# A change to a kernel

A Trainium2 kernel in raw Bass. Each change is traced through the code before it is run; then its result is given, and at the end why.

## The inputs

The reference program's inputs, by name, type and shape:

~~~text
L0_attn_input_: float32 [4, 512, 256]
L0_attn_in_proj_w: float32 [2112, 256]
L0_attn_conv1d_weight: float32 [1536, 1, 4]
L0_attn_conv1d_bias: float32 [1536]
L0_attn_z_bias: float32 [512]
L0_attn_D: float32 [64]
L0_attn_out_proj_w: float32 [256, 512]
L0_ffn_Wg1: float32 [8, 256]
L0_ffn_Wg2: float32 [8, 8]
L0_ffn_Wup: float32 [8, 128, 256]
L0_ffn_bup: float32 [8, 128]
L0_ffn_Wdown: float32 [8, 256, 128]
L0_ffn_bdown: float32 [8, 256]
L0_c: float32 [4, 256]
L0_wmod: float32 [256, 1536]
~~~

## The kernel

This version passes the check below. Parts that the changes do not touch are left out, as marked.

~~~python
from contextlib import ExitStack
import concourse.bass as bass
from concourse import mybir
P = 128
BATCH, SEQ, DM = 4, 512, 256
DI, N_HEAD, HEAD, N_GRP, D_STATE = 512, 64, 8, 8, 64
KSIZE = 4
CHUNK = 64
N_EXP, D_EXP = 8, 128
TOK = BATCH * SEQ
N_TILE = TOK // P
TPB = SEQ // P
KD = DM // P
CT_ = DI // P
N_PROJ = 4 * CT_
N_CONV = 3 * CT_
N_IN = 4 * DI + N_HEAD
EPS = 1e-5
RANGE = 60.0
G_BANK = 2
WARM_UP = 4
WARM_BANK = 7
ROW_0_ORDER = (0, 1, 2, 3, 12, 13, 4, 5, 6, 7, 8, 9, 10, 11, 14, 15)
LEVELS = 8
N_SPARSE = 3
PICKS = 2
REGION = N_SPARSE * SEQ
N_PAIR_TILE = (PICKS * REGION + N_EXP * (P - 1)) // P
N_SLOT = N_EXP * REGION
QUAD = 4
N_QUAD = -(-N_PAIR_TILE // QUAD)
RING = 8
PAIR_W = KD * D_EXP + DM
F32 = mybir.dt.float32
BF16 = mybir.dt.bfloat16
I32 = mybir.dt.int32
U32 = mybir.dt.uint32
ALU = mybir.AluOpType
ACT = mybir.ActivationFunctionType
AX = mybir.AxisListType
C_ID, C_ONE, C_TRI, C_RANK = 0, P, 2 * P, 2 * P + CHUNK
C_ALL = C_RANK + N_EXP * N_EXP
R_TRI = 0
R_THR = P
R_INC = R_THR + REGION // P
R_BASE = R_INC + N_EXP * N_EXP
R_TAU = R_BASE + N_EXP
R_EXP = R_TAU + N_PAIR_TILE
R_ALL = R_EXP + N_EXP
E_MID, E_AB, E_BH, E_AL = 0, P, 2 * P, 3 * P
E_ALL = 4 * P
S_CB = N_CONV * KSIZE
S_ZB = S_CB + N_CONV
S_D = S_ZB + CT_
S_ALL = S_D + N_HEAD
MOD_TILES = ((0, 2 * KD), (2 * KD, 6 * KD))
def program_order():
    def proj(b, *tiles):
        return [("proj", b, m) for m in tiles]
    z_tiles = range(N_CONV, N_PROJ)
    steps = [("ln1", 0), ("mod", 0), ("ln1", 1), *proj(0, 0), ("ln1", 2), *proj(0, 1), ("ln1", 3),
             ("dt", 0), *proj(0, 2), ("dt", 1), ("abs", 0), ("abs", 1), *proj(0, 3), ("exp", 0), ("exp", 1),
             *proj(0, z_tiles[0]), ("mod", 1), *proj(0, z_tiles[1]), ("log", 0), ("log", 1), *proj(0, 4),
             ("factors", 0), ("factors", 1), *proj(0, 5), ("decays",), ("flag",), *proj(0, 6), *proj(0, 7),
             ("diag", 0), *proj(0, 8), ("gates", 0), *proj(0, 9), *proj(0, 10), *proj(0, 11),
             *proj(0, z_tiles[2]), ("d_dt", 0), *proj(0, z_tiles[3])]
    pair_work = pair_steps()
    for slot in range(BATCH):
        nxt = [("proj", slot + 1, m) for m in range(N_CONV)] if slot + 1 < BATCH else []
        z_own = [("proj", slot, m) for m in z_tiles] if slot else []
        for i in range(TPB):
            prev = (slot, i - 1) if i else (slot - 1, TPB - 1)
            gap = 0
            for kind in ("tr", "", "bt", "z", "", "state", "", "out", "", "norm", "y", ""):
                if not kind:
                    steps += filling(slot, GAPS[slot][i][gap], nxt, z_own, pair_work)
                    gap += 1
                elif kind in ("z", "out", "norm"):
                    if prev[0] >= 0:
                        steps.append((kind,) + prev)
                else:
                    steps.append((kind, slot, i))
                if (slot, i, kind) == (0, 2, "y"):
                    steps.append(("d_dt", 1))
                if i == 0 and kind == "y":
                    steps.append(("fold_out", slot))
                if i == TPB - 1 and kind == "state":
                    steps.append(("diag", slot + 1))
                if i == TPB - 1 and kind == "norm":
                    steps.append(("gates", slot + 1))
    b, i = BATCH - 1, TPB - 1
    combs = [("comb", r, t) for r in range(N_SPARSE) for t in range(TPB)]
    steps += [("z", b, i), *take(pair_work), ("out", b, i), *take(pair_work, 2), ("norm", b, i), *take(pair_work, 3),
              ("hid", b), *take(pair_work, 2), ("gate1", b), *take(pair_work, 3), ("gate2", b), *take(pair_work, 5),
              ("score", b), ("fold_down", b), *take(pair_work, 3), ("spread", b), *take(pair_work, len(pair_work))]
    for e in range(N_EXP):
        steps.append(("up", b, e))
        if e:
            steps.append(("bc", b, e - 1))
            steps += take(combs, e > 4)
    steps += [("bc", b, N_EXP - 1), *take(combs, 2)]
    for i in range(TPB):
        steps += [("down", b, i), *take(combs, 2)]
    return steps
def pair_steps():
    def part(kind, q):
        if not 0 <= q < N_QUAD:
            return []
        return [(kind, q)] if kind == "gt" else [(kind, q, h) for h in range(2)]
    return [s for q in range(N_QUAD + 1) for s in part("gt", q) + part("gu", q - 1) + part("gd", q - 1)]
def take(steps, count=1):
    return [steps.pop(0) for _ in range(min(int(count), len(steps)))]
GAPS_FULL = (("p", "z", "z", "z", "z hdiag"),
             ("hid p", "p hmod", "p gate1 fold_bdn", "p", "gate2"),
             ("p", "score p", "p spread", "p rank", ""),
             ("p", "bias0 p", "p scat", "bias1", ""))
GAPS = ((("p", "p", "", "p", "hdiag"),
         ("p", "p hmod", "", "p", ""),
         ("p", "p", "", "p", ""),
         ("p", "p", "p", "", "")),
        GAPS_FULL, GAPS_FULL,
        (("z", "z", "z", "z", "hid gate1"),
         ("fold_bdn gate2", "", "score", "spread rank", "plan scat"),
         ("bias0", "bias1 plan2", "", "G", "G"),
         ("G G", "G G", "G G", "G G", "G G")))
def filling(slot, words, nxt, z_own, pair_work):
    out = []
    for word in words.split():
        if word in ("p", "z", "G"):
            out += take({"p": nxt, "z": z_own, "G": pair_work}[word])
        elif word in ("hdiag", "hmod"):
            out.append((word, slot))
        elif word in ("plan", "plan2"):
            out.append((word,))
        elif word[:-1] == "bias":
            out.append(("bias", slot - 1, int(word[-1])))
        else:
            out.append((word, slot - 1))
    return out
def bank_jobs(step, tail):
    kind = step[0]
    ffn = [7, 2, 0, 1, 3, 4, 5, 6] if tail else [7, 2]
    if kind == "mod":
        return {step: (7, 2)[step[1]]}
    if kind == "ln1":
        return {("hT", step[1], k): 2 + 2 * (step[1] % 2) + k for k in range(KD)}
    if kind == "dt":
# ... lines 148 to 152 left out
    if kind == "flag":
        return {"flag": 7}
    if kind == "proj":
        m = step[2]
        if step[1] == 0:
            n = ROW_0_ORDER.index(m)
            return {step: n % 2 if n < 8 else (0, 1, 6)[n % 3]}
        if step[1] == 1 and m < N_CONV:
            return {step: (0, 1, 7)[m % 3] if m < N_CONV - 1 else 0}
        return {step: m % 2 if m < N_CONV else (m + 1) % 2}
    if kind == "gates":
        return {step: 7}
    if kind == "tr":
        return {("xt",) + step[1:]: 2, ("cb", 0) + step[1:]: 3, ("cb", 1) + step[1:]: 4}
    if kind == "bt":
        return {step: 2}
    if kind == "state":
        jobs = {("st", 0) + step[1:]: 3, ("st", 1) + step[1:]: 4}
        if step[2] == TPB - 1:
# ... lines 172 to 181 left out
    if kind in ("gate1", "gate2"):
# ... lines 183 to 187 left out
    if kind in ("hmod", "plan", "bias"):
# ... lines 189 to 192 left out
    if kind in ("gu", "gd"):
# ... lines 194 to 201 left out
def adaln_block(nc, x_d, cT_d, wmod_d, win_d, small_d, wo_d, wg1_d, wg2_d,
                wup_d, bup_d, wdn_d, bdn_d, pairw_d, const_d, route_d, early_d, sel_d, gen_d, out_d, xs_d, ys_d):
    STEPS = program_order()
    tail_from = max(n for n, s in enumerate(STEPS) if s[0] in ("out", "norm"))
    bank_of, use_no, used = {}, {}, [0] * 8
    for n, step in enumerate(STEPS):
        for job, bank in bank_jobs(step, n > tail_from).items():
# ... lines 209 to 211 left out
    for n, step in enumerate(STEPS):
        for job, bank in bank_jobs(step, n > tail_from).items():
# ... lines 214 to 217 left out
    with ExitStack() as ctx:
        def sb(name, shape, dt=F32):
            return ctx.enter_context(nc.sbuf_tensor(name, shape, dt))
        def sem(name):
            return ctx.enter_context(nc.semaphore(name))
        ps = ctx.enter_context(nc.psum_tensor("ps", [P, 8, 512], F32))
# ... lines 224 to 241 left out
        half = sb("half", [P, 1])
        csb = sb("csb", [P, KD, BATCH])
        csil = sb("csil", [P, KD, BATCH])
        modT = sb("modT", [P, 6 * KD, BATCH])
        gates = sb("gates", [P, 1 + BATCH, DM])
        zrow = sb("zrow", [P, DM])
        dg = sb("dg", [P, 2, KD, P])
        hm = sb("hm", [P, 2, DM])
        gsg = sb("gsg", [P, 2, KD, BATCH])
        hT = sb("hT", [P, KD, TOK])
        x1 = sb("x1", [P, 2, TPB, DM])
# ... lines 253 to 295 left out
        ms = sb("ms", [P, N_SPARSE * PICKS * TPB, N_EXP])
        slot = sb("slot", [P, N_SPARSE * PICKS * TPB])
        sloti = sb("sloti", [P, N_SPARSE * PICKS * TPB], U32)
        s01 = sb("s01", [P, N_SPARSE * PICKS * TPB])
# ... lines 300 to 311 left out
        g_fac = sb("g_fac", [P, 2, N_HEAD])
        g_xs = sb("g_xs", [P, DI])
        g_st = sb("g_st", [P, 4 * CHUNK])
        g_dec = sb("g_dec", [P, N_HEAD // 2])
# ... lines 316 to 348 left out
        def x1_pair(b, h):
            if b < 2:
                return x1[:, b, 2 * h:2 * h + 2, :].rearrange("p i d -> p (i d)")
            return hT[:, h, (b - 2) * SEQ:(b - 1) * SEQ]
        def x1_tile(b, i):
            return x1_pair(b, i // 2)[:, i % 2 * DM:(i % 2 + 1) * DM]
        ld_x = [sem(f"ld_x{b}") for b in range(BATCH)]
        names = ["cst", "c", "wmod0", "wmod1", "win_x", "win_bc", "win_z", "win_dt", "early", "small", "wup", "ffn", "route"]
        ld = {n: sem("ld_" + n) for n in names}
        ld_wo = sem("ld_wo")
        ld_wd = sem("ld_wd")
        ld_bd = sem("ld_bd")
        ld_res = [sem(f"ld_res{b}") for b in range(BATCH)]
        ld_xg = [sem(f"ld_xg{r}") for r in range(RING)]
        ld_wt = [sem(f"ld_wt{r}") for r in range(RING)]
# ... lines 364 to 393 left out
        mod_ready = sem("mod_ready")
# ... lines 395 to 451 left out
        def bank(job):
            return ps[:, bank_of[job], :]
        def wait_bank(eng, job):
            eng.wait_ge(full[bank_of[job]], use_no[job] + 1)
        def done(eng, kind, tiles):
            if tiles > 0:
                where = divmod(tiles - 1, TPB)
                wait_bank(eng, (kind, 1) + where if kind == "y" else (kind,) + where)
        def halves(h):
            return slice(512 * h, 512 * h + 512)
        def tile_no(b, i):
            return b * TPB + i
        def quad_tiles(q, h=None):
            lo, hi = (QUAD * q, QUAD * (q + 1)) if h is None else (QUAD * q + 2 * h, QUAD * q + 2 * h + 2)
            return range(lo, min(hi, N_PAIR_TILE))
        def routed(t, b, k, i):
            n = (b * PICKS + k) * TPB + i
            return t[:, n:n + 1]
        def chunks_before(b, i):
            return b * (2 * TPB - 1) + 2 * i
        def releases():
            when = {("mod", 0): (mod_ready, 1), ("mod", 1): (mod_ready, 3), "flag": (flag_ready, 1)}
            for b in range(BATCH):
                for k in range(KD):
                    when["hT", b, k] = (hT_ready, KD * b + k + 1)
                    when["hid", b, k] = (hid_ready, KD * b + k + 1)
                for m in range(N_PROJ):
                    when["proj", b, m] = ((taps, 3 * (N_CONV * b + m + 1)) if m < N_CONV
                                          else (sz_ready, CT_ * b + m - N_CONV + 1))
                when["gate1", b] = (th_ready, b + 1)
# ... lines 482 to 491 left out
                for i in range(TPB):
# ... lines 493 to 498 left out
                    for a in range(2):
                        when["cb", a, b, i] = (gm_ready, 2 * n + a + 1)
                        when["st", a, b, i] = (st_ready, chunks_before(b, i) + a + 1)
                        when["y", a, b, i] = (ytok_ready, 2 * n + a + 1)
            for b in range(BATCH + 1):
                when["gates", b] = (gates_ready, b + 1)
            for h in range(2):
                when["dt", h] = (relu_ready, h + 1)
# ... lines 507 to 518 left out
        before = {}
        for job in bank_of:
            for other in bank_of:
                if bank_of[other] == bank_of[job] and use_no[other] == use_no[job] - 1:
                    before[job] = other
        def wait_bank_free(pe, job):
            if job in before:
                pe.wait_ge(*when_read[before[job]])
        G_PRE = {"pe": 1, "act": 0, "dve": 2}
        G_LEVEL = {"pe": 5, "act": 1, "dve": 7}
        G_FIRST = {"pe": 2, "act": 3, "dve": 2}
        G_OTHER = {"pe": 4, "act": 3, "dve": 7}
        def g_before(engine, n):
            rows, i = divmod(n, TPB)
            tiles_first = rows + (1 if i else 0)
            return (n * (G_PRE[engine] + LEVELS * G_LEVEL[engine]) + tiles_first * G_FIRST[engine]
                    + (n - tiles_first) * G_OTHER[engine])
        g_bank = ps[:, G_BANK, :]
        def general_pe(pe, b, i):
            n = tile_no(b, i)
            p0, a0, d0 = (g_before(e, n) for e in ("pe", "act", "dve"))
            tok = slice(i * P, (i + 1) * P)
            pe.wait_ge(*when_read[g_after[b, i]])
            for j in range(CT_):
# ... lines 543 to 545 left out
            with pe.Fori(0, LEVELS) as lv:
                pe.wait_ge(g_dve, d + lv * G_LEVEL["dve"])
                pe.wait_ge(g_table, 16 * ((LEVELS + 1) * n + 1) + 16 * lv)
                for w in range(2):
                    ins = pe.matmul(g_bank[:, w * N_HEAD:(w + 1) * N_HEAD], g_tab[:, w, :], dt[:, n, :],
                                    start=True, stop=True)
                ins.then_inc(g_pe, 1)
                pe.wait_ge(g_act, a + 1 + lv * G_LEVEL["act"])
                for par in range(2):
                    if par:
                        pe.wait_ge(g_dve, d + 4 + lv * G_LEVEL["dve"])
                    rows = slice(64 * par, 64 * par + 64)
                    for j in range(CT_):
                        ins = pe.matmul(g_bank[:, j * P:(j + 1) * P], conv[rows, b % 2, CT_ + j, tok],
                                        conv[rows, b % 2, 2 * CT_ + j, tok], start=True, stop=True)
                    ins.then_inc(g_pe, 1)
                    pe.wait_ge(g_dve, d + 2 + 3 * par + lv * G_LEVEL["dve"])
                    for j in range(CT_):
                        g = 2 * j + par
                        ins = pe.matmul(g_bank[:, j * 64:(j + 1) * 64], g_gm(n)[:, j * P:(j + 1) * P],
                                        g_xs[:, g * 64:(g + 1) * 64], start=True, stop=True)
                    ins.then_inc(g_pe, 1)
            p, a, d = (p + LEVELS * G_LEVEL["pe"], a + LEVELS * G_LEVEL["act"], d + LEVELS * G_LEVEL["dve"])
            pe.wait_ge(g_dve, d)
            pe.wait_ge(g_table, 16 * (LEVELS + 1) * (n + 1))
            for w in range(3):
                ins = pe.matmul(g_bank[:, w * N_HEAD:(w + 1) * N_HEAD], g_tab[:, w, :], dt[:, n, :],
                                start=True, stop=True)
            ins.then_inc(g_pe, 1)
            pe.wait_ge(g_act, a + 3)
            pe.wait_ge(g_dve, d + 1)
            if i:
                for par in range(2):
                    if par:
                        pe.wait_ge(g_dve, d + 3)
                    rows = slice(64 * par, 64 * par + 64)
                    for j in range(CT_):
                        ins = pe.matmul(g_bank[:, j * 64:(j + 1) * 64], conv[rows, b % 2, 2 * CT_ + j, tok],
                                        g_st[rows, j * 64:(j + 1) * 64], start=True, stop=True)
                    ins.then_inc(g_pe, 1)
                pe.wait_ge(g_dve, d + 5)
            for g in range(N_GRP):
                j, par = g // 2, g % 2
                ins = pe.matmul(ps[64 * par:64 * par + 64, G_BANK, j * 64:(j + 1) * 64],
                                btok[:, n % 2, g * 64:(g + 1) * 64], g_xs[:, g * 64:(g + 1) * 64],
                                start=True, stop=True)
            ins.then_inc(g_pe, 1)
            pe.wait_ge(g_dve, g_before("dve", n + 1))
        def general_act(act, b, i):
# ... lines 595 to 610 left out
            for par in range(2):
                rows = slice(64 * par, 64 * par + 64)
                src = ps[rows, G_BANK, 2 * N_HEAD:3 * N_HEAD].rearrange("p (j a h) -> p a j h", a=2, h=8)[:, par]
                act.activation(g_dec[rows, :].rearrange("p (j h) -> p j h", h=8), src, ACT.Exp,
                               scale=-1.0).then_inc(g_act, 1)
            act.preload_act_table(ACT.Silu)
            act.wait_ge(g_dve, g_before("dve", n + 1))
        def general_dve(dve, b, i):
# ... lines 619 to 622 left out
            def scaled(w):
                return g_fac[:, w, :, None].to_broadcast([P, N_HEAD, HEAD])
            def add_y(par, count):
                yv = y.rearrange("p (j a h d) -> p a j h d", a=2, h=8, d=HEAD)[:, par]
                u = g_fac[:, 1, :].rearrange("p (j a h) -> p a j h", a=2, h=8)[:, par]
                part = scr[:, 0, :].rearrange("p (j h d) -> p j h d", h=8, d=HEAD)
                dve.tensor_tensor(part, g_bank[:, 0:256].rearrange("p (j h d) -> p j h d", h=8, d=HEAD),
                                  u[:, :, :, None].to_broadcast([P, CT_, 8, HEAD]), ALU.mult).then_inc(g_dve, 1)
                dve.wait_ge(g_dve, count + 1)
                y3 = y.rearrange("p (j a c) -> p a j c", a=2, c=64)[:, par]
                dve.tensor_tensor(y3, y3, scr[:, 0, :].rearrange("p (j c) -> p j c", c=64),
                                  ALU.add).then_inc(g_dve, 1)
# ... lines 635 to 640 left out
            with dve.Fori(0, LEVELS) as lv:
                ld_, lp = lv * G_LEVEL["dve"], lv * G_LEVEL["pe"]
                dve.wait_ge(g_dve, d + ld_)
                dve.wait_ge(g_act, a + 1 + lv * G_LEVEL["act"])
                dve.tensor_tensor(g_xs[:, :].rearrange("p (h d) -> p h d", d=HEAD),
                                  xraw.rearrange("p (h d) -> p h d", d=HEAD), scaled(0),
                                  ALU.mult).then_inc(g_dve, 1)
# ... lines 648 to 656 left out
            dve.wait_ge(g_dve, d)
            dve.tensor_tensor(g_xs[:, :].rearrange("p (h d) -> p h d", d=HEAD),
                              xraw.rearrange("p (h d) -> p h d", d=HEAD), scaled(0), ALU.mult).then_inc(g_dve, 1)
            if i:
# ... lines 661 to 673 left out
        def g_gm(n):
            return gm[:, n % 2].rearrange("p a c -> p (a c)")
# ... lines 676 to 678 left out
        def _(sp):
# ... lines 680 to 683 left out
            def load_row(b):
                sp.dma_start(xin[:, b * TPB:(b + 1) * TPB, :], xr[b]).then_inc(ld_x[b], 16)
            def load_win(name, lo, hi):
                sp.dma_start(win[:, :, lo:hi], win_r[:, :, lo:hi]).then_inc(ld[name], 16)
# ... lines 688 to 711 left out
            def load_rows(q):
                if q >= 2:
                    wait_bank(sp, ("gt", q - 2, KD - 1))
                for t in quad_tiles(q):
                    row = sp.value_load(tab[0:1, 0, t:t + 1])
                    sp.dma_start(xg[:, t % RING, :], xs_d[bass.ds(row, P), :]).then_inc(ld_xg[t % RING], 16)
            def load_weights(q, h):
                if q >= 2:
                    wait_bank(sp, ("gd", q - 2, h))
                for t in quad_tiles(q, h):
                    e = sp.value_load(tab[0:1, 1, t:t + 1])
                    sp.dma_start(wt[:, t % RING, :], pairw_d[bass.ds(e, 1)].rearrange("o p w -> (o p) w")
                                 ).then_inc(ld_wt[t % RING], 16)
            def store_pairs(q, h):
                tiles = quad_tiles(q, h)
                n = 2 * q + h
                sp.wait_ge(ysb_ready, n + 1)
                sp.dma_start(ys_d.rearrange("(t p) d -> p t d", p=P)[:, tiles[0]:tiles[-1] + 1, :],
                             ysb[:, n % 2, 0:len(tiles) * DM].rearrange("p (t d) -> p t d", d=DM)
                             ).then_inc(stored_pair[n % 2], 16)
            def store_sparse(n):
                sp.wait_ge(comb_done, n + 1)
                b, i = divmod(n, TPB)
                sp.dma_start(outr[b][:, i, :], x1_tile(b, i)).then_inc(stored[0], 16)
            sp.dma_start(wog[:, :, :], wo_r).then_inc(ld_wo, 16)
            for b in range(2):
                sp.dma_start(x1[:, b], xr[b]).then_inc(ld_res[b], 16)
            for b in range(1, BATCH):
                done(sp, "out", TPB * b)
                sp.dma_start(wog[:, :, :], wo_r).then_inc(ld_wo, 16)
                if b + 1 < BATCH:
                    wait_bank(sp, ("gate1", b - 1))
                    for h in range(2):
                        sp.dma_start(x1_pair(b + 1, h).rearrange("p (i d) -> p i d", d=DM),
                                     xr[b + 1][:, 2 * h:2 * h + 2, :]).then_inc(ld_res[b + 1], 16)
            wait_bank(sp, ("proj", BATCH - 1, N_PROJ - 1))
            sp.dma_start(wup, wup_d.rearrange("(k p) n -> p k n", p=P)).then_inc(ld["wup"], 16)
            sp.dma_start(wdg, wdn_d.rearrange("e p n -> p e n")).then_inc(ld_wd, 16)
# ... lines 750 to 764 left out
            for i in range(TPB):
                sp.wait_ge(x2_ready, i + 1)
                sp.dma_start(outr[BATCH - 1][:, i, :], x1_tile(BATCH - 1, i)).then_inc(stored[1], 16)
            sp.wait_ge(stored[0], 16 * N_SPARSE * TPB)
            sp.wait_ge(stored[1], 16 * TPB)
        @block.gpsimd
        def _(pool):
            chain = [0]
            def link(ins):
                chain[0] += 1
                ins.then_inc(pool_chain, 1)
                pool.wait_ge(pool_chain, chain[0])
            def rstd(n):
                pool.wait_ge(var_ready, n + 1)
                link(pool.tensor_scalar(rst[:, n % 2], mv[:, n % 2, 1:2], EPS, None, ALU.add))
                pool.tensor_tensor(rst[:, n % 2], rst[:, n % 2], half[:, 0:1], ALU.pow).then_inc(rstd_ready, 1)
            def scaled_row(m):
                b, i = divmod(m, TPB)
                pool.wait_ge(xn_ready, N_TILE + m + 1)
                pool.wait_ge(hm_ready, b + 1)
                if i == 0 and b >= 2:
                    pool.wait_ge(scattered, 16 * PICKS * TPB * (b - 1))
                r = hb[:, b % 2, i, :]
                link(pool.tensor_tensor(r, xn[:, m % 4, :], hm[:, 0, :], ALU.mult))
                pool.tensor_tensor(r, r, hm[:, 1, :], ALU.add).then_inc(hb_ready, 1)
            def fold_bias(b):
                pool.wait_ge(ld["ffn"], 64)
                pool.wait_ge(gates_ready, b + 2)
                if b >= 2:
                    wait_bank(pool, ("bias", b - 2, 1))
                pool.tensor_tensor(bdg[:, b % 2, :], bdn[:, :], gates[0:N_EXP, b + 1, :],
                                   ALU.mult).then_inc(bdg_ready, 1)
            pool.memset(half[:, :], -0.5).then_inc(consts_made, 1)
            pool.wait_ge(consts_made, 1)
            for step in STEPS:
# ... lines 800 to 848 left out
                elif kind == "fold_out":
                    b = step[1]
                    pool.wait_ge(gates_ready, b + 1)
                    pool.wait_ge(ld_wo, 16 * (b + 1))
                    pool.tensor_tensor(wog[:, :, :], wog[:, :, :], gates[:, 0:1, :].to_broadcast([P, CT_, DM]),
                                       ALU.mult).then_inc(wog_ready, 1)
                elif kind == "y":
# ... lines 856 to 872 left out
                elif kind == "fold_down":
                    b = step[1]
                    pool.wait_ge(ld_wd, 16)
                    pool.wait_ge(gates_ready, b + 2)
                    pool.tensor_tensor(wdg, wdg, gates[:, b + 1:b + 2, :].to_broadcast([P, N_EXP, DM]),
                                       ALU.mult).then_inc(wdg_ready, 1)
                    fold_bias(b)
# ... lines 880 to 893 left out
        def _(act):
            pending = []
            hold_silu = False
            def silu_conv():
                b, m = pending.pop(0)
                act.wait_ge(taps, 3 * (N_CONV * b + m + 1))
                dst = conv[:, b % 2, m, :]
                act.activation(dst, dst, ACT.Silu).then_inc(silu_done, 1)
# ... lines 902 to 904 left out
            for step in STEPS:
                kind = step[0]
                if kind == "ln1":
                    b = step[1]
                    act.wait_ge(mod_ready, 2)
                    for k in range(KD):
                        wait_bank(act, ("hT", b, k))
                        act.activation(hT[:, k, b * SEQ:(b + 1) * SEQ], bank(("hT", b, k)), ACT.Identity,
                                       bias=modT[:, k, b:b + 1],
                                       scale=modT[:, KD + k, b:b + 1]).then_inc(hT_ready, 1)
                elif kind == "mod" and step[1] == 1:
                    act.wait_ge(ld["cst"], 16)
                    act.wait_ge(ld["early"], 32)
# ... lines 918 to 923 left out
                elif kind == "exp":
                    h = step[1]
                    hold_silu = True
                    act.wait_ge(abs_ready, h + 1)
                    act.activation(sp_t[:, halves(h)], sp_t[:, halves(h)], ACT.Exp,
# ... lines 929 to 943 left out
                elif kind == "decays":
                    for n in range(4):
# ... lines 946 to 948 left out
                        for par in range(2):
                            rows = slice(64 * par, 64 * par + 64)
                            src = ps[rows, bank_of[("D", n)], 0:cnt * N_HEAD].rearrange(
                                "p (i j a h) -> p i j a h", j=CT_, a=2, h=8)[:, :, :, par, :]
                            dst = dec[rows, 8 * h:8 * h + cnt, which, :].rearrange("p i (j h) -> p i j h", h=8)
                            ins = act.activation(dst, src, ACT.Exp, scale=-1.0)
                            ins.then_inc(dec_ready, 1)
                elif kind == "proj":
                    b, m = step[1:]
                    wait_bank(act, step)
# ... lines 959 to 972 left out
                    else:
                        if m == N_CONV and b:
                            act.wait_ge(yT_ready, TPB * b)
                        act.activation(sz[:, m - N_CONV, :], bank(step), ACT.Silu,
                                       bias=zb[:, m - N_CONV:m - N_CONV + 1]).then_inc(sz_ready, 1)
                    while pending and not hold_silu:
                        silu_conv()
                    if m < N_CONV:
                        pending.append((b, m))
                elif kind == "gates":
                    b = step[1]
                    wait_bank(act, step)
                    act.wait_ge(wog_ready, b)
                    src = bank(step).rearrange("p (a d) -> p a d", a=2)
                    if b == 0:
                        act.activation(gates[:, 0, :], src[:, 0], ACT.Copy).then_inc(gates_ready, 1)
                    elif b == BATCH:
                        act.activation(gates[:, b, :], src[:, 1], ACT.Copy).then_inc(gates_ready, 1)
                    else:
                        act.activation(gates[:, 0:b + 1:b, :], src, ACT.Copy).then_inc(gates_ready, 1)
                elif kind == "hmod":
                    b = step[1]
# ... lines 995 to 1005 left out
                elif kind == "gu":
# ... lines 1007 to 1011 left out
                    for t in quad_tiles(q, h):
                        cols, own = (slice(t % n * P, (t % n + 1) * P) for n in (QUAD, 2))
                        act.activation(hq[:, q % 2, cols], bank(step)[:, own], ACT.Silu,
                                       bias=bupt[:, t:t + 1]).then_inc(hq_ready, 1)
                elif kind == "tr":
                    b, i = step[1:]
                    n = tile_no(b, i)
                    while i == 0 and pending:
                        silu_conv()
                    wait_bank(act, ("xt", b, i))
# ... lines 1022 to 1078 left out
        def _(dve):
            chain = [0]
            def link(ins):
                chain[0] += 1
                ins.then_inc(dve_chain, 1)
                dve.wait_ge(dve_chain, chain[0])
            def stats(src, n):
                if n >= 2:
                    dve.wait_ge(xn_ready, n - 1)
                link(dve.bn_stats(bns[:, n % 2, :], src))
                dve.bn_aggr(mv[:, n % 2, :], bns[:, n % 2, :]).then_inc(var_ready, 1)
            def row_stats(b):
                dve.wait_ge(ld_x[b], 16)
                for i in range(TPB):
                    chain[0] += 1
                    dve.bn_stats(bns1[:, b % 2, i, :], xin[:, tile_no(b, i), :]).then_inc(dve_chain, 1)
                for i in range(TPB):
                    dve.wait_ge(dve_chain, chain[0] - TPB + 1 + i)
                    dve.bn_aggr(mv1[:, tile_no(b, i), :], bns1[:, b % 2, i, :]).then_inc(var_ready, 1)
            def normalize(src, n):
# ... lines 1099 to 1107 left out
                if n >= 4:
# ... lines 1109 to 1111 left out
                    else:
                        wait_bank(dve, ("hT", group, 1) if group < BATCH else ("hid", group - BATCH, 1))
                dve.tensor_scalar(xn[:, n % 4, :], src, mean, rstd,
                                  ALU.subtract, ALU.mult).then_inc(xn_ready, 1)
            def of_row(t, b):
                return t[:, b * PICKS * TPB:(b + 1) * PICKS * TPB]
            def picked(b, by_expert, out):
                m = of_row(ms, b)
                link(dve.tensor_tensor(m.rearrange("p (k i) e -> p k i e", k=PICKS), m01[:, b],
                                       by_expert[:, None, :, :].to_broadcast([P, PICKS, TPB, N_EXP]), ALU.mult))
                return dve.tensor_reduce(of_row(out, b), m, AX.X, ALU.add)
            out_of_range = [None]
            pending = []
            def older_taps():
                b, m = pending.pop()
                c = N_CONV * b + m
                dve.wait_ge(tap0, c + 1)
                for s in range(1, KSIZE):
                    if s > 1:
                        dve.wait_ge(taps, 3 * c + s - 1)
                    dst = conv[:, b % 2, m, s:SEQ]
                    dve.scalar_tensor_tensor(
                        out=dst, in0=bank(("proj", b, m))[:, 0:SEQ - s], scalar=cw[:, m, KSIZE - 1 - s:KSIZE - s],
                        in1=dst, op0=ALU.mult, op1=ALU.add).then_inc(taps, 1)
            dve.memset(g_xs[:, :], 0.0).then_inc(zeros_made, 1)
            dve.memset(zrow[:, :], 0.0).then_inc(zrow_made, 1)
            dve.memset(macc[:, 0, :], 0.0).then_inc(macc_ready, 1)
            row_stats(0)
            for step in STEPS:
                kind = step[0]
                if pending and (kind == "proj" or kind == "tr" and step[2] == 0):
                    older_taps()
                due = bool(pending)
                if kind == "mod":
                    half_no = step[1]
                    wait_bank(dve, step)
                    lo, hi = MOD_TILES[half_no]
                    dve.tensor_copy(modT[:, lo:hi, :].rearrange("p m b -> p (m b)"),
                                    bank(step)[:, lo * BATCH:hi * BATCH]).then_inc(mod_ready, 1)
                    dve.wait_ge(mod_ready, 2 * half_no + 1)
                    which = (1, 4)[half_no]
                    m = modT[:, which * KD:(which + 1) * KD, :]
                    dve.tensor_scalar(m, m, 1.0, None, ALU.add).then_inc(mod_ready, 1)
                elif kind == "ln1":
                    b = step[1]
                    for i in range(TPB):
                        n = tile_no(b, i)
                        normalize(xin[:, n, :], n)
                    if b + 1 < BATCH:
                        row_stats(b + 1)
                elif kind == "exp":
# ... lines 1163 to 1169 left out
                    dve.scalar_tensor_tensor(out=sp_m[:, s], in0=bank(("dt", h)), scalar=0.0, in1=sp_m[:, s],
                                             op0=ALU.max, op1=ALU.subtract).then_inc(relu_ready, 1)
                elif kind == "log":
                    h = step[1]
                    dve.wait_ge(ln_ready, h + 1)
# ... lines 1175 to 1188 left out
                elif kind == "diag":
# ... lines 1190 to 1193 left out
                    for a, (which, row) in enumerate(((2, b), (5, b - 1))):
                        if not 0 <= row < BATCH:
                            continue
                        for k in range(KD):
                            dve.tensor_scalar(scr[:, a, k * P:(k + 1) * P], ident,
                                              modT[:, which * KD + k, row:row + 1], None,
                                              ALU.mult).then_inc(diag_ready, 1)
                elif kind == "gates":
                    wait_bank(dve, step)
                elif kind == "hdiag":
# ... lines 1204 to 1217 left out
                elif kind == "d_dt":
                    h = step[1]
                    dve.wait_ge(dt_ready, h + 1)
                    dve.reciprocal(fq_f[:, halves(h)], dt_f[:, halves(h)]).then_inc(inverse_ready, 1)
                elif kind == "proj" and step[2] < N_CONV:
                    pending.append(step[1:])
                elif kind == "tr":
                    b, i = step[1:]
# ... lines 1226 to 1228 left out
                    for par in range(2):
                        job = ("cb", par, b, i)
                        wait_bank(dve, job)
                        dve.tensor_tensor(
# ... lines 1233 to 1235 left out
                            ALU.mult).then_inc(gm_ready, 1)
                elif kind == "state":
                    b, i = step[1:]
                    n = tile_no(b, i)
                    for c in range(2):
# ... lines 1241 to 1250 left out
                        dve.wait_ge(dec_ready, 8)
                        if i == 0 and c == 0:
                            dve.tensor_tensor(new, pst.rearrange("p (h d) -> p h d", d=HEAD), d,
                                              ALU.mult).then_inc(st_ready, 1)
# ... lines 1255 to 1288 left out
                elif kind == "out":
# ... lines 1290 to 1296 left out
                    stats(r, N_TILE + n)
                elif kind == "norm":
                    b, i = step[1:]
                    normalize(x1_tile(b, i), N_TILE + tile_no(b, i))
# ... lines 1301 to 1345 left out
                elif kind == "rank":
# ... lines 1347 to 1351 left out
                    dve.wait_ge(slotf_ready, b + 1)
                    link(picked(b, slf, slot))
                    dve.tensor_copy(of_row(sloti, b), of_row(slot, b)).then_inc(slot_ready, 1)
                    link(dve.tensor_reduce(mrow[:, :], mk[:, :, :].rearrange("p i e -> p e i"), AX.X, ALU.add))
                    dve.tensor_tensor(macc[:, b + 1, :], macc[:, b, :], mrow[:, :], ALU.add).then_inc(macc_ready, 1)
# ... lines 1357 to 1384 left out
                elif kind == "plan2":
# ... lines 1386 to 1393 left out
                    link(dve.tensor_reduce(ysl[:, :], ms[:, :, :], AX.X, ALU.add))
                    dve.tensor_tensor(ysloti[:, :], ysl[:, :], slot[:, :], ALU.add).then_inc(yslot_ready, 1)
                elif kind == "bias":
                    b, h = step[1:]
# ... lines 1398 to 1409 left out
                elif kind == "comb":
# ... lines 1411 to 1418 left out
                    link(dve.scalar_tensor_tensor(out=y0, in0=y1, scalar=routed(s01, b, 1, i), in1=y0,
                                                  op0=ALU.mult, op1=ALU.add))
                    link(dve.tensor_tensor(y0, y0, gates[:, 1 + b, :], ALU.mult))
                    dve.tensor_tensor(r, r, y0, ALU.add).then_inc(comb_done, 1)
                elif kind == "bc":
# ... lines 1424 to 1427 left out
                elif kind == "down":
# ... lines 1429 to 1433 left out
                    dve.tensor_tensor(r, bank(step)[:, 0:DM], r, ALU.add).then_inc(x2_ready, 1)
                if due and pending:
                    older_taps()
        @block.tensor
        def _(pe):
            def tile_cols(i):
                return slice(i * P, (i + 1) * P)
            def transpose_norm(b, name):
                first = 0 if name == "hT" else N_TILE
# ... lines 1443 to 1454 left out
            def to_tokens(job, base):
                b, i = job[1:]
                wait_bank_free(pe, job)
                for j in range(CT_):
                    ins = pe.transpose(bank(job)[:, tile_cols(j)], conv[:, b % 2, base + j, tile_cols(i)], ident)
                ins.then_inc(full[bank_of[job]], 1)
            out_of_range = [None]
            pe.wait_ge(zeros_made, 1)
            for _ in range(WARM_UP):
                ins = pe.matmul(ps[:, WARM_BANK, :], g_xs[:, 0:P], g_xs[:, :], start=True, stop=True)
            ins.then_inc(warmed, 1)
            pe.wait_ge(warmed, 1)
            pe.wait_ge(ld["cst"], 16)
            for step in STEPS:
                kind = step[0]
                if kind == "mod":
                    pe.wait_ge(ld[("wmod0", "wmod1")[step[1]]], 16)
                    pe.wait_ge(csil_ready, 1)
                    wait_bank_free(pe, step)
                    for m in range(*MOD_TILES[step[1]]):
                        for k in range(KD):
                            ins = pe.matmul(bank(step)[:, m * BATCH:(m + 1) * BATCH], wmod[:, k, m * P:(m + 1) * P],
                                            csil[:, k, :], start=(k == 0), stop=(k == KD - 1))
                    ins.then_inc(full[bank_of[step]], 1)
                elif kind == "ln1":
                    transpose_norm(step[1], "hT")
                elif kind == "dt":
# ... lines 1482 to 1487 left out
                        pe.wait_ge(hT_ready, KD * (n // TPB + 1))
                        for k in range(KD):
                            ins = pe.matmul(bank(job)[:, i * N_HEAD:(i + 1) * N_HEAD], hT[:, k, tile_cols(n)],
                                            win[:, k, 4 * DI:N_IN], start=(k == 0), stop=(k == KD - 1))
                    ins.then_inc(full[bank_of[job]], 1)
                elif kind == "factors":
                    h = step[1]
                    job = ("E", h)
                    pe.wait_ge(dt_ready, h + 1)
                    pe.wait_ge(ld["early"], 32)
                    wait_bank_free(pe, job)
                    pe.matmul(bank(job), early[:, E_MID:E_MID + P], dt_f[:, 512 * h:512 * h + 512],
                              start=True, stop=True).then_inc(full[bank_of[job]], 1)
                elif kind == "decays":
                    pe.wait_ge(dt_ready, 2)
                    for n in range(4):
                        job = ("D", n)
                        wait_bank_free(pe, job)
                        lo = 512 * (n % 2)
                        cnt = 512 if n < 3 else 448
                        if n < 2:
                            ins = pe.matmul(bank(job), early[:, E_AB:E_AB + P], dt_f[:, lo:lo + cnt], start=True, stop=True)
                        else:
                            pe.matmul(bank(job)[:, 0:cnt], early[:, E_BH:E_BH + P], dt_f[:, lo:lo + cnt],
                                      start=True, stop=False)
                            ins = pe.matmul(bank(job)[:, 0:cnt], early[:, E_AL:E_AL + P],
                                            dt_f[:, lo + N_HEAD:lo + N_HEAD + cnt], start=False, stop=True)
                        ins.then_inc(full[bank_of[job]], 1)
                elif kind == "flag":
                    pe.wait_ge(clip_counted, 2)
                    wait_bank_free(pe, "flag")
                    pe.matmul(bank("flag")[:, 0:2], cst[:, C_ONE:C_ONE + P], flg[:, :],
                              start=True, stop=True).then_inc(full[bank_of["flag"]], 1)
                    pe.wait_ge(flag_ready, 1)
                    out_of_range[0] = pe.value_load(flag[0:1, 0:1])
                elif kind == "proj":
                    b, m = step[1:]
                    wait_bank_free(pe, step)
                    if b == 0 and m in (0, CT_, N_CONV):
                        pe.wait_ge(ld[{0: "win_x", CT_: "win_bc", N_CONV: "win_z"}[m]], 16)
                    pe.wait_ge(hT_ready, KD * (b + 1))
                    for k in range(KD):
                        ins = pe.matmul(bank(step), win[:, k, m * P:(m + 1) * P], hT[:, k, b * SEQ:(b + 1) * SEQ],
                                        start=(k == 0), stop=(k == KD - 1))
                    ins.then_inc(full[bank_of[step]], 1)
                elif kind == "gates":
                    b = step[1]
                    wait_bank_free(pe, step)
                    made = KD * (2 * b + 1) if b < BATCH else 2 * KD * b
                    pe.wait_ge(diag_ready, made)
                    for a, row in enumerate((b, b - 1)):
                        if not 0 <= row < BATCH:
                            continue
                        for k in range(KD):
                            ins = pe.matmul(bank(step)[:, a * DM + k * P:a * DM + (k + 1) * P],
                                            cst[:, C_ONE:C_ONE + P], scr[:, a, k * P:(k + 1) * P],
                                            start=True, stop=True)
                    ins.then_inc(full[bank_of[step]], 1)
                elif kind == "hmod":
                    b = step[1]
                    wait_bank_free(pe, step)
                    pe.wait_ge(dg_ready, 2 * KD * (b + 1))
                    for a in range(2):
                        for k in range(KD):
                            ins = pe.matmul(bank(step)[:, a * DM + k * P:a * DM + (k + 1) * P],
                                            cst[:, C_ONE:C_ONE + P], dg[:, a, k, :], start=True, stop=True)
                    ins.then_inc(full[bank_of[step]], 1)
                elif kind == "rank":
                    b = step[1]
                    job = ("rk", b)
                    wait_bank_free(pe, job)
                    pe.wait_ge(bf_made, 2)
                    pe.wait_ge(mk_ready, b + 1)
                    pe.wait_ge(macc_ready, b + 1)
                    out = bank(job)[:, 0:TPB * N_EXP]
                    pe.matmul(out, trib[:, :], mk[:, :, :], start=True, stop=False, skip_group_check=True)
                    for back in range(1, TPB):
                        pe.matmul(out[:, back * N_EXP:], onesb[:, :], mk[:, 0:TPB - back, :], start=False, stop=False,
                                  skip_group_check=True)
                    pe.matmul(out.rearrange("p (i e) -> p i e", e=N_EXP), onesb[:, :],
                              macc[:, b:b + 1, :].to_broadcast([P, TPB, N_EXP]), start=False, stop=True,
                              skip_group_check=True).then_inc(full[bank_of[job]], 1)
                elif kind == "plan":
                    wait_bank_free(pe, step)
                    pe.wait_ge(macc_ready, N_SPARSE + 1)
                    pe.matmul(bank(step)[:, 0:N_EXP], onesb[:, :], macc[:, N_SPARSE, :], start=True,
                              stop=True).then_inc(full[bank_of[step]], 1)
                elif kind == "bias":
                    b, h = step[1:]
                    wait_bank_free(pe, step)
                    pe.wait_ge(bdg_ready, b + 1)
                    pe.wait_ge(sT_ready, b + 1)
                    for j in range(2):
                        ins = pe.matmul(bank(step)[:, j * DM:(j + 1) * DM], sT[:, tile_cols(2 * h + j)], bdg[:, b % 2, :],
                                        start=True, stop=True)
                    ins.then_inc(full[bank_of[step]], 1)
                elif kind == "gt":
# ... lines 1585 to 1603 left out
                elif kind == "gd":
                    q, h = step[1:]
                    wait_bank_free(pe, step)
                    for t in quad_tiles(q, h):
                        pe.wait_ge(hq_ready, t + 1)
                        j = t % 2
                        ins = pe.matmul(bank(step)[:, j * DM:(j + 1) * DM], hq[:, q % 2, tile_cols(t % QUAD)],
                                        wt[:, t % RING, KD * D_EXP:], start=True, stop=True)
                    ins.then_inc(full[bank_of[step]], 1)
                elif kind == "tr":
# ... lines 1614 to 1616 left out
                    for par in range(2):
                        rows = slice(64 * par, 64 * par + 64)
                        job = ("cb", par, b, i)
                        wait_bank_free(pe, job)
                        for j in range(CT_):
                            for c in range(2):
                                t = slice(i * P + c * CHUNK, i * P + (c + 1) * CHUNK)
                                ins = pe.matmul(
                                    ps[64 * c:64 * c + 64, bank_of[job], j * CHUNK:(j + 1) * CHUNK],
                                    conv[rows, b % 2, CT_ + j, t], conv[rows, b % 2, 2 * CT_ + j, t],
                                    start=True, stop=True)
                        ins.then_inc(full[bank_of[job]], 1)
                elif kind == "bt":
                    to_tokens(step, CT_)
                elif kind == "state":
                    b, i = step[1:]
                    n = tile_no(b, i)
                    pe.wait_ge(btok_ready, n + 1)
                    pe.wait_ge(xv_ready, n + 1)
                    for c in range(2):
                        job = ("st", c, b, i)
                        if job not in bank_of:
                            continue
                        rows = slice(64 * c, 64 * c + 64)
                        wait_bank_free(pe, job)
                        for g in range(N_GRP):
                            j, par = g // 2, g % 2
                            ins = pe.matmul(ps[64 * par:64 * par + 64, bank_of[job], j * CHUNK:(j + 1) * CHUNK],
                                            btok[rows, n % 2, g * 64:(g + 1) * 64],
                                            xv[rows, n % 2, g * 64:(g + 1) * 64], start=True, stop=True)
                        ins.then_inc(full[bank_of[job]], 1)
                elif kind == "y":
# ... lines 1649 to 1654 left out
                    for j in range(CT_):
                        for par, c in ((0, 0), (1, 1), (0, 1), (1, 0)):
                            if i == 0 and c == 0:
                                continue
                            rows = slice(64 * par, 64 * par + 64)
                            k = chunks_before(b, i) + c - 1
                            t = slice(i * P + c * CHUNK, i * P + (c + 1) * CHUNK)
                            ins = pe.matmul(
                                ps[64 * c:64 * c + 64, bank_of[("y", par, b, i)], j * CHUNK:(j + 1) * CHUNK],
                                conv[rows, b % 2, 2 * CT_ + j, t], st[rows, k % 4, j * CHUNK:(j + 1) * CHUNK],
                                start=(j == 0), stop=False, skip_group_check=True)
                            if j == CT_ - 1:
                                ins.then_inc(yo_done, 1)
                    pe.wait_ge(yo_done, 4 * n + 2 - 2 * b)
                    for par in range(2):
                        job = ("y", par, b, i)
                        for j in range(CT_):
                            g = 2 * j + par
                            for c in range(2):
                                rows = slice(64 * c, 64 * c + 64)
                                last = pe.matmul(
                                    ps[rows, bank_of[job], j * CHUNK:(j + 1) * CHUNK],
                                    gm[rows, n % 2, par, j * CHUNK:(j + 1) * CHUNK],
                                    xv[rows, n % 2, g * 64:(g + 1) * 64],
                                    start=(i == 0 and c == 0 and j == 0), stop=True, skip_group_check=True)
                        if par == 0:
                            last.then_inc(full[bank_of[job]], 1)
# ... lines 1682 to 1714 left out
                elif kind == "gate2":
# ... lines 1716 to 1718 left out
                    for i in range(TPB):
                        ins = pe.matmul(bank(step)[:, i * N_EXP:(i + 1) * N_EXP], th[:, tile_cols(i)], wg2[:, :],
                                        start=True, stop=True)
                    ins.then_inc(full[bank_of[step]], 1)
                elif kind == "spread":
# ... lines 1724 to 1748 left out
                elif kind == "bc":
                    b, e = step[1:]
                    wait_bank_free(pe, step)
                    pe.wait_ge(sT_ready, b + 2)
                    pe.matmul(bank(step), sel[:, e, :], s3T[:, :], start=True, stop=True).then_inc(
                        full[bank_of[step]], 1)
                elif kind == "down":
# ... lines 1756 to 1759 left out
                    out = bank(step)[:, 0:DM]
                    pe.matmul(out, sT[:, tile_cols(i)], bdg[:, b % 2, :], start=True, stop=False)
                    for e in range(N_EXP):
                        pe.wait_ge(hs_ready, e + 1)
# ... lines 1764 to 1790 left out
def _route_constants():
    import numpy as np
    r = np.zeros((P, R_ALL), np.float32)
    k = np.arange(P)
    e = np.arange(N_EXP)
    r[:, R_TRI:R_TRI + P] = k[:, None] < k[None, :]
    r[:, R_THR:R_INC] = np.arange(REGION // P) * P
    r[:, R_INC:R_BASE] = (e[None, :] <= e[:, None]).astype(np.float32).reshape(1, -1)
    r[:, R_BASE:R_TAU] = e * REGION
    r[:, R_TAU:R_EXP] = np.arange(N_PAIR_TILE)
    r[:, R_EXP:R_ALL] = e
    return r
# ... lines 1803 to 1819 left out
def kernel(**inputs):
# ... lines 1821 to 1825 left out
    def by_tile(v):
        return cont(np.moveaxis(v.reshape((-1, P) + v.shape[1:]), 0, 1))
# ... lines 1828 to 1852 left out
    args = [nc.dram_tensor(n, v.shape, mybir.dt.from_np(v.dtype), kind="ExternalInput").ap()
            for n, v in arrays.items()]
    args.append(nc.dram_tensor("out", (BATCH, SEQ, DM), F32, kind="ExternalOutput").ap())
    args.append(nc.dram_tensor("pair_rows", (N_SLOT, DM), F32).ap())
    args.append(nc.dram_tensor("pair_out", (N_PAIR_TILE * P, DM), F32).ap())
# ... lines 1858 to 1861 left out
~~~

## The check

Each version is built for the chip and then run in the instruction-level simulator with its race detector on. The run must end, and the outputs must be finite and agree with the reference within bounds. A version can fail by a data race, a semaphore race, a deadlock, NaN or inf, wrong values, a read of memory that it has not written, or a refusal by the build. The simulator fills memory that was never written with NaN and refuses most reads of bytes that still belong to an earlier tile. The race detector takes semaphore waits and drains, with what follows from them, as order. Queue order serves between TensorE's matmuls and transposes, except in the row-tile case below; on another engine it does not order a compute instruction's write after an earlier compute instruction's read, whatever the distance. It also counts as data races, when nothing orders them, two engines on one PSUM bank and 32-partition quadrant, reads included; two matmuls from different row tiles of one tiling mode into one bank and quadrant; and two Pool instructions in which different Q7 cores both read or both write the same 16 partitions, the cores being counted from each operand's start partition. A wait on an engine's compute instruction covers its earlier compute instructions. Most reads of SBUF or PSUM bytes last written under another tensor's name are refused, padding included.

## Change 1, to the kernel above

~~~diff
--- before.py
+++ after.py
@@ -20,6 +20,7 @@
 G_BANK = 2
 WARM_UP = 4
 WARM_BANK = 7
+BUSY = slice(256, 512)
 ROW_0_ORDER = (0, 1, 2, 3, 12, 13, 4, 5, 6, 7, 8, 9, 10, 11, 14, 15)
 LEVELS = 8
 N_SPARSE = 3
@@ -58,9 +59,9 @@
     def proj(b, *tiles):
         return [("proj", b, m) for m in tiles]
     z_tiles = range(N_CONV, N_PROJ)
-    steps = [("ln1", 0), ("mod", 0), ("ln1", 1), *proj(0, 0), ("ln1", 2), *proj(0, 1), ("ln1", 3),
+    steps = [("ln1", 0), ("mod", 0), ("busy", 6, 7), ("ln1", 1), *proj(0, 0), ("ln1", 2), *proj(0, 1), ("busy", 4, 7), ("ln1", 3),
              ("dt", 0), *proj(0, 2), ("dt", 1), ("abs", 0), ("abs", 1), *proj(0, 3), ("exp", 0), ("exp", 1),
-             *proj(0, z_tiles[0]), ("mod", 1), *proj(0, z_tiles[1]), ("log", 0), ("log", 1), *proj(0, 4),
+             *proj(0, z_tiles[0]), ("mod", 1), ("busy", 4, 5), *proj(0, z_tiles[1]), ("log", 0), ("log", 1), *proj(0, 4),
              ("factors", 0), ("factors", 1), *proj(0, 5), ("decays",), ("flag",), *proj(0, 6), *proj(0, 7),
              ("diag", 0), *proj(0, 8), ("gates", 0), *proj(0, 9), *proj(0, 10), *proj(0, 11),
              *proj(0, z_tiles[2]), ("d_dt", 0), *proj(0, z_tiles[3])]
@@ -87,7 +88,7 @@
                 if i == TPB - 1 and kind == "state":
                     steps.append(("diag", slot + 1))
                 if i == TPB - 1 and kind == "norm":
-                    steps.append(("gates", slot + 1))
+                    steps += [("busy", 6, 6), ("gates", slot + 1)]
     b, i = BATCH - 1, TPB - 1
     combs = [("comb", r, t) for r in range(N_SPARSE) for t in range(TPB)]
     steps += [("z", b, i), *take(pair_work), ("out", b, i), *take(pair_work, 2), ("norm", b, i), *take(pair_work, 3),
@@ -1530,6 +1531,9 @@
                         ins = pe.matmul(bank(step), win[:, k, m * P:(m + 1) * P], hT[:, k, b * SEQ:(b + 1) * SEQ],
                                         start=(k == 0), stop=(k == KD - 1))
                     ins.then_inc(full[bank_of[step]], 1)
+                elif kind == "busy":
+                    for _ in range(step[1]):
+                        pe.matmul(ps[:, step[2], BUSY], g_xs[:, 0:P], g_xs[:, 0:DM], start=True, stop=True)
                 elif kind == "gates":
                     b = step[1]
                     wait_bank_free(pe, step)
~~~

### Trace

1. The hunks, in order.
 - `BUSY = slice(256, 512)`: a column range, the upper half of a 512-column fp32 bank.
 - `program_order`, first list: adds `("busy", 6, 7)` after `("mod", 0)`, `("busy", 4, 7)` after `*proj(0, 1)`, and `("busy", 4, 5)` after `("mod", 1)`.
 - Slot loop: `("busy", 6, 6)` goes before each `("gates", slot + 1)`, so four times.
 - TensorE: a `busy` branch issues `step[1]` matmuls into `ps[:, step[2], BUSY]` from `g_xs`. It has no wait and no increment.

2. Operands. `g_xs[:, 0:P]` is a 128x128 stationary operand and `g_xs[:, 0:DM]` is 128x256 moving; both are fp32 in SBUF. The output is 256 fp32 columns inside one bank, on all four quadrants. The warm-up matmul has the same form with 512 columns, so the shapes are legal.

3. Is `g_xs` written before the first busy? `dve.memset(g_xs[:, :], 0.0).then_inc(zeros_made, 1)` writes it, and TensorE runs `pe.wait_ge(zeros_made, 1)` before the step loop. Later writers are in `general_dve`. The printed end of `general_pe` waits on `g_before("dve", n + 1)`, so a later busy comes after them. What decides when that path runs is partly left out.

4. Side effect on the other engines. On DVE, a busy step with `due` true reaches `if due and pending: older_taps()`. After `proj(0, 1)`, the taps of tile 1 now run in the busy step, ahead of `("ln1", 3)`. Could that block? `older_taps` waits on `tap0 >= 2`, whose producing lines are left out; by their use they belong to ACT's handling of `proj(0, 1)`, and the printed TensorE work for that tile needs only `hT_ready >= 2` and its bank. No cycle shows. For the new kind, the end of `bank_jobs` is left out. `mod` and `ln1` return before any fall-through, so they are unaffected.

5. First busy, bank 7. `return {step: (7, 2)[step[1]]}` puts `("mod", 0)` in bank 7. TensorE runs m = 0..3 with k = 0, 1, which is eight matmuls into columns 0..15. The last carries `ins.then_inc(full[bank_of[step]], 1)`, raising `full[7]` to 1 as the bank's first counted job (the warm-up increments `warmed` instead). The very next TensorE instructions are the six busy matmuls into bank 7, columns 256..511.

6. Who reads bank 7 then? DVE's `mod` branch does `wait_bank(dve, step)`, that is `full[7] >= 1`, then `tensor_copy(modT[:, 0:4, :]..., bank(step)[:, 0:16])` and only then increments `mod_ready`. All 128 partitions of bank 7 are read.

7. Is there an edge between that read and the busy writes? The read waits for the mod matmul, which precedes busy in the queue; it waits for nothing in busy. In the other direction busy would have to wait for `mod_ready >= 1`, which `releases` names as the event for `("mod", 0)`: `(mod_ready, 1)`. The busy branch calls no `wait_bank_free`, and no TensorE wait stands between the increment of `full[7]` and busy. So the copy and the six writes are unordered.

8. Do disjoint columns save it? Columns 0..15 and 256..511 share no byte, so the copied values would not be overwritten. The bank is still the unit: the Trainium skill's PSUM page states that TensorE writing and VectorE reading one bank and quadrant together is a collision, even at disjoint columns. Here all four quadrants are shared. The check counts that pair as a data race.

9. The remaining busies. `("busy", 4, 7)` follows `proj(0, 1)`. TensorE's projection wait `hT_ready >= 2` follows ACT's `mod_ready >= 2`, so the mod copy is finished by then. `("busy", 4, 5)` follows the `dt` steps, whose waits reach `hT_ready >= 8` for n = 15, so the last `hT` read of bank 5 is past; other users of bank 5 lie in omitted lines. `("busy", 6, 6)` meets bank 6, which row 0 projections use through `(0, 1, 6)[n % 3]`; the late tenants of that bank are also in omitted lines. Those two stay undecided, and nothing further is needed.

10. Weighing. Certain on every schedule, and met almost at the start, is the first busy: TensorE writes bank 7 while DVE's copy of `("mod", 0)` out of bank 7 has no ordering against it. Operand legality, initialisation and the shifted taps raise nothing earlier. Values would probably agree, since the written columns differ, but the race detector should report the bank conflict first. The forecast is a data race.

Verdict before the run: it fails with a data race (chance of passing: 4 in 100).

### Result

The version failed with a data race.

~~~text
PsumBankConflict: PSUM bank conflict (core 0): DVE READ(ps) and the earlier PE WRITE(ps) both use PSUM bank 7, partitions 0-31, and nothing orders them: the earlier instruction is PE instruction #26 and engine DVE is only synchronized with PE instructions through #20.
Prior Instruction I-4894 :  PE Matmult out=[dt.float32@ps_set+3840:[[4096, 128], [1, 256]]] in=[dt.float32@g_xs_set:[[512, 128], [1, 256]], dt.float32@g_xs_set:[[512, 128], [1, 128]]] start_tensor_calc=True stop_tensor_calc=True tile_size=(128, 128) tile_position=(0, 0) 
Current Instruction I-2310 : DVE TensorCopy wait:S[bank7_full]>=1 out=[dt.float32@modT_set:[[48, 128], [1, 16]]] in=[dt.float32@ps_set+3584:[[4096, 128], [1, 16]]]  update:S[mod_ready]++1
~~~

## Trying a fix

Step 7 found it: PE instruction #26 is a `("busy", 6, 7)` matmul, and DVE's `TensorCopy` out of bank 7 is synchronized with PE only through #20. The filler needs a bank without an unread result; bank 6 has no tenant yet, and a wait would stall the filler.

~~~diff
--- before.py
+++ after.py
@@ -60,5 +60,5 @@
         return [("proj", b, m) for m in tiles]
     z_tiles = range(N_CONV, N_PROJ)
-    steps = [("ln1", 0), ("mod", 0), ("busy", 6, 7), ("ln1", 1), *proj(0, 0), ("ln1", 2), *proj(0, 1), ("busy", 4, 7), ("ln1", 3),
+    steps = [("ln1", 0), ("mod", 0), ("busy", 6, 6), ("ln1", 1), *proj(0, 0), ("ln1", 2), *proj(0, 1), ("busy", 4, 7), ("ln1", 3),
              ("dt", 0), *proj(0, 2), ("dt", 1), ("abs", 0), ("abs", 1), *proj(0, 3), ("exp", 0), ("exp", 1),
              *proj(0, z_tiles[0]), ("mod", 1), ("busy", 4, 5), *proj(0, z_tiles[1]), ("log", 0), ("log", 1), *proj(0, 4),
~~~

Before the first busy only banks 2, 3 and 7 have tenants, so bank 6 has no reader, and any later reader waits for a later TensorE result. The second busy may keep bank 7, since `hT_ready` implies the copy is done. The risk lies in the unpatched busies: bank 5 after `("mod", 1)` and bank 6 before the gates, whose tenants are partly in omitted lines. A result still unread there would be the same conflict. Chance of passing: 66 in 100.

The patched version failed with a data race.

~~~text
PsumBankConflict: PSUM bank conflict (core 0): DVE READ(ps) and the earlier PE WRITE(ps) both use PSUM bank 6, partitions 0-31, and nothing orders them: the earlier instruction is PE instruction #447 and engine DVE is only synchronized with PE instructions through #441. Two engines may not access one 2048-byte PSUM bank within the same 32-partition quadrant at the same time, reads included and whether or not their bytes overlap (here partitions 0-127 on PE and 0-127 on DVE): the bank is one single-ported RAM per partition and the hardware does not arbitrate. On trn2 the NEFF runs to completion and NRT reports TRAINIUM_NC_ERROR_TYPE_PSUM_COLLISION (NRT_EXEC_COMPLETED_WITH_ERR, code 1004), a colliding read can return corrupted data and a colliding Activation or DVE write is mostly dropped; measured for every pairing of a PE write, an Activation read or write and a DVE read or write in one block, clean across quadrants and across banks. Order the two with a semaphore wait, or put them on different banks. (neuron-cc's scheduler fences such pairs, in a pass concourse does not run; Tile se
~~~

### A second try, on top of the first

The first fault is gone; a second one that it hid now shows, in bank 6 before the gates. Recounting the printed matmuls and taking four each for `z` and `out`, whose TensorE lines are left out, puts `("out", 0, 2)` likely at #438 to #441 and the six `("busy", 6, 6)` matmuls at #442 to #447. DVE's read is synchronized only through #441, so it likely reads the output tile in bank 6 while PE, with no wait, writes there. The slot-loop line that inserts the busy set this off, in each of four slots. A repair can order each busy behind the read of the bank's latest tenant. Another bank would rest on left-out lines, so the branch looks the tenant up by `bank_of` and `use_no` and waits on `when_read`, which covers every busy.

~~~diff
--- before.py
+++ after.py
@@ -1467,5 +1467,5 @@
             pe.wait_ge(warmed, 1)
             pe.wait_ge(ld["cst"], 16)
-            for step in STEPS:
+            for step_no, step in enumerate(STEPS):
                 kind = step[0]
                 if kind == "mod":
@@ -1533,4 +1533,8 @@
                     ins.then_inc(full[bank_of[step]], 1)
                 elif kind == "busy":
+                    tenants = [job for s in STEPS[:step_no] for job in bank_jobs(s, False)
+                               if bank_of.get(job) == step[2]]
+                    if tenants:
+                        pe.wait_ge(*when_read[max(tenants, key=use_no.get)])
                     for _ in range(step[1]):
                         pe.matmul(ps[:, step[2], BUSY], g_xs[:, 0:P], g_xs[:, 0:DM], start=True, stop=True)
~~~

Each busy now follows the read of the latest job in its bank, and later readers wait for later TensorE results, so both directions are ordered. The awaited reads belong to earlier steps, whose TensorE work is already issued, so a deadlock looks unlikely. The risks are a job without an entry in `when_read`, a reader that its entry does not cover, and pair work in slot 3, whose lines are omitted. Chance of passing: 84 in 100.

The patched version passed the check.

The run confirms the bank 6 repair. It cures the fault, though it was not run on a chip. "which covers every busy" is too wide: the first busy finds no tenant and gets no wait. The message shows one conflict; "in each of four slots" is inferred, since the bank of `out` and its entry in `when_read` are in left-out lines. The count to #447 also guessed at left-out transposes, not only `z` and `out`. The six fillers before each `("gates", slot + 1)` give up their overlap with that read. The waits for banks 7 and 5 were not tested alone.

## Why change 1 failed

What decides is the bank and quadrant, not the bytes, as the check's clause and the Trainium skill's PSUM page both put it. Most printed TensorE branches call `wait_bank_free` before they write a reused bank, and it waits on `when_read` for the previous job; `general_pe` waits on `when_read` directly. `busy` did neither.

The second fault falls under the same rule. A bank whose earlier jobs have been read is free for filler only until its next job fills it, so the order must be against the latest tenant at that point of the program.

A chip could be harmed too, by that page: a TensorE write meeting a VectorE read in one bank and quadrant raises `PSUM_COLLISION` and mostly returns wrong data to the reader, even at disjoint columns.

The trace in hindsight. The forecast was right, and steps 5 to 8 decided it. Step 4 rested on the left-out end of `bank_jobs` and the `tap0` producers, and step 9 on left-out tenants of banks 5 and 6. Step 9 left bank 6 before the gates undecided, and the first try's run showed a real conflict there, hidden until then by the first. "Nothing further is needed" held for the forecast, but not for a repair. The patched version keeps every `busy` step, with the first one moved to bank 6.

To carry over. When filler matmuls are added to keep TensorE active, check at each place that no ScalarE or VectorE read or write can be pending in the bank and quadrants they write, even in other columns. An earlier job's full-count lets its reader start; it does not hold back the next TensorE write.
